# A change to a kernel

A Trainium2 kernel in raw Bass. Each change is traced through the code before it is run; then its result is given, and at the end why.

## The inputs

The reference program's inputs, by name, type and shape:

~~~text
x: float32 [50000, 128]
src: int32 [12500]
dst: int32 [12500]
edge_type_16: int32 [12500]
edge_weight: float32 [12500]
L0_gnn_pool_w: float32 [128, 128]
L0_gnn_pool_b: float32 [128]
L0_gnn_ln_pool_g: float32 [128]
L0_gnn_ln_pool_b: float32 [128]
L0_gnn_final_w: float32 [256, 128]
L0_gnn_final_b: float32 [128]
L0_gnn_ln_final_g: float32 [128]
L0_gnn_ln_final_b: float32 [128]
L0_gnn_coeff_raw: float32 []
L1_gnn_weight: float32 [9, 128, 128]
L1_gnn_comp: float32 [16, 8]
L1_gnn_bias: float32 [128]
~~~

## The kernel

This version passes the check below. Parts that the changes do not touch are left out, as marked.

~~~python
from contextlib import ExitStack
from functools import partial
import concourse.bass as bass
from concourse import mybir
P = 128
CH = 4
SRC = CH
NB = 8
REL = 16
PARTS = 3
LN_EPS = 1e-5
SKIP = 1 << 20
SLOTS = 4
TYPE_TILES = 8
LINE_BLOCKS = 4
GATHER_SLOTS = 4
OUT_LAG = 5
UNIT = 4
LEAD = 5
PAIR = 2
LATE = 8
COEF_SLOTS = 3
MASK_TILES = 14
APART_TILES = 7
APART = -3.0e38
ALU = mybir.AluOpType
ACT = mybir.ActivationFunctionType
# ... lines 28 to 32 left out
AX_X = mybir.AxisListType.X
def need(eng, sem, count):
    if isinstance(count, int) and count <= 0:
        return
    eng.wait_ge(sem, count)
class Chain:
    def __init__(self, eng, sem):
        self.eng, self.sem, self.count = eng, sem, 0
    def mark(self, ins):
        ins.then_inc(self.sem, 1)
        self.count += 1
        return self.count
    def need(self, at):
        self.eng.wait_ge(self.sem, at)
    def link(self, ins):
        self.need(self.mark(ins))
def gnn_kernel(nc, x, src_cols, dst_cols, dst_next_cols, dst_rows, dst_prev_rows, type_line,
               weight_cols, pool_w, pool_b, ln_pool_g, ln_pool_b, final_w, final_b, ln_final_g, ln_final_b,
               coeff_raw, weight, comp, bias, out):
    N, D = x.shape
    TILES = src_cols.shape[1]
    EP = TILES * P
    ROWS = CH * P
    DENSE = -(-N // ROWS)
    TAIL = (N - (DENSE - 1) * ROWS) // CH
    EDGE = -(-TILES // CH)
    GROUPS = DENSE + EDGE
    LAST_TILES = TILES - (EDGE - 1) * CH
    PAIRS = TILES // PAIR
    BLOCKS = -(-TILES // TYPE_TILES)
    LINES = -(-BLOCKS // LINE_BLOCKS)
    LINE_STEP = EDGE // 6
    TYPE_STEP = GROUPS - 13
    EDGE_ORDER = DENSE + 6
    DEGREES = TYPE_STEP - 5
    assert TILES % MASK_TILES == 0
    assert DENSE == TILES and D == P and (N - (DENSE - 1) * ROWS) % CH == 0 and TILES % PAIR == 0
    LAST_A = GROUPS + 6
    UNITS = -(-TILES // UNIT)
    LAST_C = UNITS + 2
    x1_table = nc.dram_tensor("x1_table", [N + EP, D], F32).ap()
    mask_line = nc.dram_tensor("mask_line", [1, TILES * P], U8).ap()
    apart_line = nc.dram_tensor("apart_line", [1, TILES * P], BF16).ap()
    x_dst_table = nc.dram_tensor("x_dst_table", [P, TILES * D], F32).ap()
    coef_line = nc.dram_tensor("coef_line", [TILES, NB, P], F32).ap()
    with ExitStack() as ctx:
        def sb(name, shape, dt=F32):
            return ctx.enter_context(nc.sbuf_tensor(name, shape, dt))
        def sem(name):
            return ctx.enter_context(nc.semaphore(name))
# ... lines 83 to 129 left out
        st = sb("st", [P, 8, 3 * CH + 1])
# ... lines 131 to 137 left out
        hn = work[:, 4 * CH:8 * CH, :].rearrange("p (b c) d -> p b c d", b=4)
# ... lines 139 to 142 left out
        def bias_rows(k, n):
            return y_root[0:PARTS, (12 + 2 * k) * D:(12 + 2 * k + n) * D].rearrange("p (v d) -> p v d", v=n)
        def bias_halves(k, n):
            return y_root[0:PARTS, (20 + k) * D:(20 + k) * D + n * D // 2].bitcast(BF16).rearrange("p (v d) -> p v d", v=n)
# ... lines 147 to 150 left out
        sums = agg_now[:, :, 0:UNIT, :]
        y_rows = work[:, 0:2 * UNIT, :].rearrange("p (b t) d -> p b t d", b=2)
        ps = ctx.enter_context(nc.psum_tensor("ps", [P, 8, 512], F32))
        def banks(a, n):
            return ps[:, a:a + n, :].rearrange("p b n -> p (b n)")
        XT, H = banks(0, 2), [banks(2, 1), banks(3, 1)]
        VT, HE, PT = banks(4, 1), ps[:, 5, 0:D], ps[:, 5, D:2 * D]
        Y = [banks(6, 1), banks(7, 1)]
        HALF = NB // 2
        DT = banks(1, 1)
        GT, GX, MT, ST = banks(4, 1), [banks(k, 1) for k in (4, 5, 0, 1)], [banks(2, 1), banks(3, 1)], [banks(6, 1), banks(7, 1)]
        TY = banks(5, 1)
        names = ("first_in", "pool_in", "rest_in", "coeff_in", "e_weight_in", "vectors_in", "bases_in", "rows_of_dst_in", "index_in", "edges_in", "mask_made", "mask_stored",
                 "types_in", "comp_in", "types_cast", "types_t", "onehot_made", "onehot_pe", "onehot_copied", "line_pe", "line_made", "const_ready", "ident_ready", "scat_ready",
                 "setup_dve", "bases_dve", "base_sums", "bases_ready", "soft_dve", "soft_act", "pe_a", "act_a", "pe_b", "pe_e", "act_h", "dve_q", "act_q",
                 "dve_t", "dve_te", "pool_b", "apart_stored", "agg_ready", "act_e", "scaled", "e_ready", "dve_v", "dve_x", "act_x", "dve_o", "pe_c", "pe_cp", "act_c", "dve_scan", "pe_d",
                 "act_y", "act_o", "dve_own", "deg_dve", "deg_pe", "root_centred", "col_sums", "root_ready", "c_own", "pe_g", "act_g",
                 "dve_prod", "pe_m", "dve_y", "dve_sum", "pe_s", "dve_r", "act_r", "act_out")
        S = {n: sem(n) for n in names}
        def sems(name, n):
            return [sem(f"{name}{j}") for j in range(n)]
        rows_in, dst_in, src_in = sems("rows_in", SLOTS), sems("dst_in", SLOTS), sems("src_in", SLOTS)
        dst_stored = sems("dst_stored", SLOTS)
        x1_stored, x1_scattered, out_stored = sems("x1_stored", 2), sems("x1_scattered", LEAD), sems("out_stored", 2)
        x1_in, out_scattered = sems("x1_in", GATHER_SLOTS), sems("out_scattered", SLOTS)
        line_stored, coefs_in = sems("line_stored", LINES), sems("coefs_in", COEF_SLOTS)
        masks_in, apart_in = sems("masks_in", TILES // MASK_TILES), sems("apart_in", 2)
        full = (DENSE - 1) * ROWS
        x_groups, x1_groups, out_groups = (
            t[0:full, :].rearrange("(g p c) d -> g p (c d)", p=P, c=CH) for t in (x, x1_table, out))
        x_tail, x1_tail, out_tail = (t[full:N, :].rearrange("(p c) d -> p (c d)", c=CH) for t in (x, x1_table, out))
        W_TOP, W_POOL, W_BOT, W_ROOT, W_BASE = 0, 1, 2, 3, 4
        GAM_F, BET_F, GAM_P, BET_P = 3, 4, 5, 6
        N_CONST = 10
        X1_ACT = CH - 1
        def tiles_in(q):
            return min(UNIT, TILES - q * UNIT)
        def products_upto(q, h, j):
            pairs = tiles_in(q) // PAIR
            return q * (UNIT // PAIR) * 2 + h * pairs + j + 1
        def line_of(c, k):
            r, rest = divmod(c - TYPE_STEP - 2 - k, LINE_STEP)
            return r if rest == 0 and 0 <= r < LINES else None
        def blocks_of(r):
            return range(r * LINE_BLOCKS, min((r + 1) * LINE_BLOCKS, BLOCKS))
        def tiles_of(block):
            return min(TYPE_TILES, TILES - block * TYPE_TILES)
        RES, TOP, ROOT, EDG = 0, CH, 2 * CH, 3 * CH
        def cols(a, b):
            return slice(a * D, b * D)
        def is_group(c, k):
            return 0 <= c - k < GROUPS
        def is_dense(c, k):
            return 0 <= c - k < DENSE
        def is_tile(c, k):
            return 0 <= c - LATE - k < TILES
        def since(c, first, every):
            assert (c - first) % every == 0
            return (c - first) // every
        def x1_tile(g, m):
            return x1[:, g % 2, m, :] if g < DENSE else agg_all[:, (g - DENSE) * CH + m, :]
        block = ctx.enter_context(nc.Block(no_gpsimd_drain=True))
        @block.sync
        def _(sp):
            def load(c):
                g, slot = c, c % SLOTS
                flat = rows[:, slot, 0:CH, :].rearrange("p c d -> p (c d)")
                if c == DENSE - 1:
                    into, of = flat[0:TAIL], x_tail
                elif c < DENSE:
                    into, of = flat, x_groups[g]
                elif c == GROUPS - 1:
                    into, of = flat[:, 0:LAST_TILES * D], x_dst_table[:, (g - DENSE) * CH * D:TILES * D]
                else:
                    into, of = flat, x_dst_table[:, bass.ds((g - DENSE) * CH * D, CH * D)]
                sp.dma_start(into, of).then_inc(rows_in[slot], 16)
# ... lines 227 to 236 left out
            def apart_load(k):
                need(sp, S["dve_scan"], (k - 1) * APART_TILES)
                part = slice(k * APART_TILES * P, (k + 1) * APART_TILES * P)
                sp.dma_start(apart[:, k % 2, :], apart_line[:, part].broadcast_to([P, APART_TILES * P])) \
                    .then_inc(apart_in[k % 2], 16)
            def since_apart(c):
                k, rest = divmod(c - LATE - 6, APART_TILES)
                return k + 1 if rest == 0 and 0 <= k and (k + 1) * APART_TILES < TILES else None
            def coef_load(q):
                r = q * PAIR // (TYPE_TILES * LINE_BLOCKS)
                sp.wait_ge(line_stored[r], 16 * len(blocks_of(r)))
                used = q - COEF_SLOTS
                if used >= 0:
                    sp.wait_ge(S["dve_prod"], products_upto(used * PAIR // UNIT, 1, used % (UNIT // PAIR)))
                sp.dma_start(coefs[:, q % COEF_SLOTS, :, :, :].rearrange("p t b e -> p (t b e)"),
                             coef_line[q * PAIR:(q + 1) * PAIR].rearrange("(o t) b e -> o (t b e)", o=1)
                             .broadcast_to([P, PAIR * NB * P])).then_inc(coefs_in[q % COEF_SLOTS], 16)
            def step(s):
                c = s
                b = c % 2
                if c == 2:
                    sp.wait_ge(S["mask_made"], 2)
                    sp.dma_start(apart_line.rearrange("o (t e) -> (o t) e", e=P), apart_rows[:, :]).then_inc(S["apart_stored"], 16)
                    sp.dma_start(mask_line.rearrange("o (t e) -> (o t) e", e=P), same_rows[:, :]).then_inc(S["mask_stored"], 16)
                if c == 4:
                    sp.wait_ge(S["apart_stored"], 16)
                    apart_load(0)
                    sp.wait_ge(S["mask_stored"], 16)
# ... lines 265 to 278 left out
                if is_group(c, -1) and c + 1 >= SLOTS:
                    sp.wait_ge(S["dve_v"], s - 2)
                    load(c + 1)
                k = since_apart(c)
                if k is not None:
                    apart_load(k)
                if c == 24:
                    sp.dma_start(w_cen[:, W_BASE:W_BASE + NB, :], weight[0:NB].rearrange("b k n -> k b n")) \
                        .then_inc(S["bases_in"], 16)
                if c == 26:
                    sp.dma_start(types_i[:, :], type_line.rearrange("o (t e) -> (o t) e", e=P)) \
                        .then_inc(S["types_in"], 16)
                    sp.wait_ge(S["const_ready"], N_CONST)
                if 28 <= c < 28 + TYPE_TILES:
                    k = c - 28
                    sp.dma_start(comp_blocks[k * REL:(k + 1) * REL, k * NB:(k + 1) * NB], comp) \
                        .then_inc(S["comp_in"], 16)
                if is_dense(c, 4):
                    sp.wait_ge(S["act_x"], s - 3)
                    sp.wait_ge(S["dve_x"], s - 3)
                    b_ = x1[:, b, :, :].rearrange("p c d -> p (c d)")
                    tail = c - 4 == DENSE - 1
                    sp.dma_start(x1_tail if tail else x1_groups[s - 4], b_[0:TAIL] if tail else b_) \
                        .then_inc(x1_stored[b], 16)
                if is_dense(c, 7):
                    sp.wait_ge(S["dve_o"], s - 6)
                    b_ = outb[:, b, :, :].rearrange("p c d -> p (c d)")
                    tail = c - 7 == DENSE - 1
                    sp.dma_start(out_tail if tail else out_groups[s - 7], b_[0:TAIL] if tail else b_) \
                        .then_inc(out_stored[b], 16)
                r = line_of(c, 5)
                if r is not None:
                    sp.wait_ge(S["line_made"], r + 1)
                    for j, k in enumerate(blocks_of(r)):
                        n = tiles_of(k)
# ... lines 314 to 322 left out
        def _(pool):
# ... lines 324 to 342 left out
            def indirect(*args):
                return pool.indirect_dma_start(*args, bounds_check=last_node, oob_is_err=False)
            def by(columns, t):
                return bass.IndirectOffsetOnAxis(ap=columns[:, t:t + 1].bitcast(U32), axis=0)
            def gather(rows_of, table, columns, t):
                return pool.indirect_dma_start(rows_of, None, table, by(columns, t))
            def gather_src(t):
                slot = t % SLOTS
                gather(rows[:, slot, SRC, :], x[:, :], src_i, t).then_inc(src_in[slot], 16)
            def gather_dst(t):
                slot = t % SLOTS
                indirect(x_dst[:, slot, :], None, x[:, :], by(dst_i, t)).then_inc(dst_in[slot], 16)
            def scale_src(t):
                slot = t % SLOTS
                pool.wait_ge(src_in[slot], 16 * (t // SLOTS + 1))
                r = rows[:, slot, SRC, :]
                pool.tensor_tensor(r, r, e_scale[:, t:t + 1].broadcast_to([P, D]), ALU.mult).then_inc(S["scaled"], 1)
            def step(s):
                b = s % 2
                if s == 3:
                    pool.wait_ge(S["vectors_in"], 16 * 4)
                if is_dense(s, 3):
                    pool.wait_ge(S["dve_t"], s - 2)
                    h = hn[:, (s - 3) % SLOTS, :, :]
                    pool.tensor_tensor(h, h, vec_raw[:, BET_F:BET_F + 1, :].broadcast_to([P, CH, D]),
                                       ALU.add).then_inc(S["pool_b"], 1)
                if is_tile(s, -3):
                    t = s + 3 - LATE
                    if t >= SLOTS:
                        pool.wait_ge(dst_stored[t % SLOTS], 16 * since(t, t % SLOTS, SLOTS))
                    gather_dst(t)
                if is_tile(s, -1):
                    if s + 1 == LATE:
                        pool.wait_ge(S["e_ready"], 1)
                    scale_src(s + 1 - LATE)
                if is_tile(s, -3):
                    need(pool, S["pe_a"], s)
                    gather_src(s + 3 - LATE)
                if is_group(s, 4) and not is_dense(s, 4):
                    d = s - 4 - DENSE
                    n = LAST_TILES if s - 4 == GROUPS - 1 else CH
                    if d == 0:
                        pool.wait_ge(S["scat_ready"], 1)
                        for j in range(2):
                            pool.wait_ge(x1_stored[j], 16 * (DENSE // 2))
                    pool.wait_ge(S["act_x"], s - 3)
                    pool.wait_ge(S["dve_x"], s - 3)
                    for m in range(n):
                        pool.indirect_dma_start(x1_table[:, :], by(scat_x, d * CH + m), x1_tile(s - 4, m), None) \
                            .then_inc(x1_scattered[d % LEAD], 16)
            for s in range(LAST_A + 1):
                step(s)
            for j in range(LEAD):
                tiles = sum(min(CH, TILES - d * CH) for d in range(j, EDGE, LEAD))
                pool.wait_ge(x1_scattered[j], 16 * tiles)
            for j in range(2):
                pool.wait_ge(out_stored[j], 16 * (DENSE // 2))
            def gather_x1(q):
                slot = q % GATHER_SLOTS
                for n in range(tiles_in(q)):
                    gather(gathered[:, slot * UNIT + n, :], x1_table[0:N, :], src_i, q * UNIT + n) \
                        .then_inc(x1_in[slot], 16)
            for q in range(GATHER_SLOTS - 1):
                gather_x1(q)
            def step_c(s):
                ahead, done = s + GATHER_SLOTS - 1, s - OUT_LAG
                if ahead < UNITS:
                    need(pool, S["pe_g"], s)
                    gather_x1(ahead)
                if 0 <= done < UNITS:
                    pool.wait_ge(S["act_out"], done + 1)
                    for n in range(tiles_in(done)):
                        indirect(out[:, :], by(scat_i, done * UNIT + n), out_tiles[:, done % SLOTS * UNIT + n, :], None) \
                            .then_inc(out_scattered[done % SLOTS], 16)
            for s in range(UNITS + OUT_LAG):
                step_c(s)
            for j in range(SLOTS):
                pool.wait_ge(out_scattered[j], 16 * sum(tiles_in(q) for q in range(j, UNITS, SLOTS)))
        @block.tensor
        def _(pe):
            pe.wait_ge(S["ident_ready"], 1)
            pe.wait_ge(S["const_ready"], N_CONST)
            def step(s):
                c = s
                slot, b = c % SLOTS, c % 2
                if c == 5:
                    pe.wait_ge(S["root_ready"], 2)
                def turned():
                    if is_group(c, 5):
                        pe.wait_ge(S["act_x"], s - 4)
                        pe.wait_ge(S["dve_x"], s - 4)
                        need(pe, S["act_c"], s - 5)
                        for m in range(CH):
                            last = pe.transpose(VT[:, cols(m, m + 1)], x1_tile(c - 5, m), ident[:, :])
                        last.then_inc(S["pe_c"], 1)
                def root_bias():
                    if is_group(c, 6):
                        if is_dense(c, 8):
                            pe.wait_ge(S["dve_o"], s - 7)
                        elif c >= 8:
                            pe.wait_ge(S["act_o"], s - 7 - DENSE)
                        pe.matmul(Y[b], ones3[:, :], root_bias3[:, :], start=True, stop=False, skip_group_check=True)
                def rooted():
                    if is_group(c, 6):
                        pe.wait_ge(S["act_c"], s - 5)
                        for m in range(CH):
                            last = pe.matmul(Y[b][:, cols(m, m + 1)], x1T[:, b, m, :], w_cen[:, W_ROOT, :],
                                             start=False, stop=True, skip_group_check=True)
                        last.then_inc(S["pe_d"], 1)
                def rows_turned():
                    if is_group(c, 0):
                        need(pe, S["act_a"], s)
                        pe.wait_ge(rows_in[slot], 16 * since(c + SLOTS, slot, SLOTS))
                        if is_tile(c, 0):
                            pe.wait_ge(S["scaled"], s + 1 - LATE)
                        for m in range(CH + 1 if is_tile(c, 0) else CH):
                            last = pe.transpose(XT[:, cols(m, m + 1)], rows[:, slot, m, :], ident[:, :])
                        last.then_inc(S["pe_a"], 1)
                def first_bias():
                    if c == 1:
                        pe.wait_ge(S["setup_dve"], 1)
                    if is_group(c, 1):
                        need(pe, S["dve_t"], s - 2)
                        if is_group(c, 3) and not is_dense(c, 3):
                            pe.wait_ge(S["dve_v"], s - 2)
                        pe.matmul(H[1 - b], ones3[:, :], bias3[:, :], start=True, stop=False, skip_group_check=True)
                def first_layer():
                    if is_group(c, 1):
                        pe.wait_ge(S["act_a"], s)
                        if not is_dense(c, 1):
                            pe.wait_ge(S["agg_ready"], c - DENSE)
                        for m in range(CH):
                            last = pe.matmul(H[1 - b][:, cols(m, m + 1)], xT[:, 1 - b, m, :], w_cen[:, W_TOP, :],
                                             start=False, stop=is_dense(c, 1), skip_group_check=True)
                            if not is_dense(c, 1):
                                last = pe.matmul(H[1 - b][:, cols(m, m + 1)], agg_all[:, (c - 1 - DENSE) * CH + m, :],
                                                 w_cen[:, W_BOT, :], start=False, stop=True, skip_group_check=True)
                        last.then_inc(S["pe_b"], 1)
                def pooled_turned():
                    if is_tile(c, 4):
                        pe.wait_ge(S["dve_scan"], s - LATE - 3)
                    if is_tile(c, 2):
                        pe.wait_ge(S["dve_te"], s - LATE - 1)
                    if is_tile(c, 3):
                        pe.wait_ge(S["dve_te"], s - LATE - 2)
                        pe.transpose(PT, pooled[:, 1 - b, :], ident[:, :]).then_inc(S["pe_cp"], 1)
                def pooled_layer():
                    if is_tile(c, 2):
                        pe.wait_ge(S["dve_te"], s - LATE - 1)
                    if is_tile(c, 4):
                        pe.wait_ge(S["dve_scan"], s - LATE - 3)
                    if is_tile(c, 1):
                        if c == LATE + 1:
                            pe.wait_ge(S["setup_dve"], 3)
                        pe.matmul(HE, ones3[:, :], pool_bias3[:, :], start=True, stop=False, skip_group_check=True)
                        pe.matmul(HE, xT[:, 1 - b, SRC, :], w_cen[:, W_POOL, :],
                                  start=False, stop=True, skip_group_check=True).then_inc(S["pe_e"], 1)
# ... lines 500 to 517 left out
                if c == TYPE_STEP:
                    pe.wait_ge(S["types_cast"], 1)
                    pe.wait_ge(S["dve_scan"], TILES)
                    pe.transpose(TY[:, 0:TILES], types_f[:, :], ident[0:TILES, 0:TILES]).then_inc(S["types_t"], 1)
                r = line_of(c, 0)
# ... lines 523 to 540 left out
            def ends():
                pe.wait_ge(S["deg_dve"], 1)
                pe.matmul(DT[0:1, 0:TILES], seg[:, 1, P - 1:P], ident[0:TILES, 0:TILES], start=True, stop=True)
                pe.matmul(DT[0:1, P:P + TILES], seg[:, 2, P - 1:P], ident[0:TILES, 0:TILES], start=True, stop=True) \
                    .then_inc(S["deg_pe"], 1)
            def carries():
                pe.wait_ge(S["deg_dve"], 2)
                pe.matmul(DT[0:TILES, 0:1], carry[0:1, 2, 0:TILES], one[0:1, 0:1], start=True, stop=True) \
                    .then_inc(S["deg_pe"], 1)
            def to_columns():
                pe.wait_ge(S["deg_dve"], 3)
                pe.transpose(DT[:, 0:TILES], seg[:, 4, :], ident[0:TILES, 0:TILES]).then_inc(S["deg_pe"], 1)
            def root_column_sums():
                pe.wait_ge(S["root_centred"], 1)
                pe.matmul(GT[:, 0:D], ones_sq[:, :], w_cen[:, W_ROOT, :], start=True, stop=True) \
                    .then_inc(S["col_sums"], 1)
            def base_column_sums(h):
                pe.wait_ge(S["bases_dve"], (h + 1) * NB // 4)
                pe.wait_ge(S["deg_dve"], 4)
                need(pe, S["bases_ready"], h)
                half = w_cen[:, W_BASE + h * NB // 2:W_BASE + (h + 1) * NB // 2, :].rearrange("p m d -> p (m d)")
                pe.matmul(DT, ones_sq[:, :], half, start=True, stop=True).then_inc(S["base_sums"], 1)
# ... lines 563 to 567 left out
            pe.wait_ge(S["deg_dve"], 4)
            pe.wait_ge(S["dve_o"], DENSE)
            pe.wait_ge(S["dve_scan"], TILES)
            pe.wait_ge(S["dve_t"], GROUPS)
            pe.wait_ge(S["line_made"], LINES)
            pe.wait_ge(S["act_a"], GROUPS)
            pe.wait_ge(S["bases_ready"], 2)
            def turned_rows(q):
                slot = q % GATHER_SLOTS
                bank = GX[q % len(GX)]
                if q >= len(GX):
                    pe.wait_ge(S["dve_prod"], products_upto(q - len(GX), 1, UNIT // PAIR - 1))
                pe.wait_ge(x1_in[slot], 16 * UNIT * (q // GATHER_SLOTS) + 16 * tiles_in(q))
                for n in range(tiles_in(q)):
                    last = pe.transpose(bank[:, cols(n, n + 1)], gathered[:, slot * UNIT + n, :], ident[:, :])
                last.then_inc(S["pe_g"], 1)
# ... lines 584 to 608 left out
        def _(act):
            vectors = (final_b, bias, pool_b, ln_final_g, ln_final_b, ln_pool_g, ln_pool_b)
            def vector_in(v, landed):
                act.dma_start(vec_raw[:, v, :], vectors[v].broadcast_to([P, D])).then_inc(landed, 16)
            act.dma_start(soft[:, 0:1], coeff_raw.broadcast_to([P, 1])).then_inc(S["coeff_in"], 16)
            vector_in(0, S["first_in"])
            vector_in(1, S["rest_in"])
# ... lines 616 to 621 left out
            def softplus():
                act.wait_ge(S["soft_dve"], 1)
                nc.scalar.activation(soft[:, 2:3], soft[:, 1:2], ACT.Exp, scale=-1.0).then_inc(S["soft_act"], 1)
                act.wait_ge(S["soft_act"], 1)
                nc.scalar.activation(soft[:, 3:4], soft[:, 2:3], ACT.Ln, bias=1.0).then_inc(S["soft_act"], 1)
                nc.scalar.activation(soft[:, 6:7], soft[:, 2:3], ACT.Sqrt)
            def later_loads():
                act.dma_start(dst_n[:, :], dst_next_cols).then_inc(S["edges_in"], 16)
            def step(s):
                c = s
                b = c % 2
                def squared(bank, kind):
                    for m in range(CH):
                        last = nc.scalar.activation(junk[:, kind * CH + m, :], bank[:, cols(m, m + 1)], ACT.Square,
                                                    accum_out=power[:, b, 1, TOP + kind * CH + m:TOP + kind * CH + m + 1])
                    return last
                def turned():
                    if is_group(c, 5):
                        act.wait_ge(S["pe_c"], s - 4)
                        need(act, S["pe_d"], s - 6)
                        nc.scalar.copy(x1T[:, 1 - b, :, :].rearrange("p c d -> p (c d)"), VT).then_inc(S["act_c"], 1)
                def roots():
                    if 2 <= c <= GROUPS + 3:
                        act.wait_ge(S["dve_q"], s - 1)
                        if is_group(c, 5):
                            act.wait_ge(S["act_x"], s - 4)
                        nc.scalar.activation(st[:, 7, :], st[:, 6, :], ACT.Sqrt, scale=float(D)).then_inc(S["act_q"], 1)
                def rooted():
                    if is_dense(c, 6):
                        act.wait_ge(S["pe_d"], s - 5)
                        squared(Y[b], 1).then_inc(S["act_y"], 1)
                    elif is_group(c, 6):
                        act.wait_ge(S["pe_d"], s - 5)
                        if c - 6 - DENSE == EDGE - 4:
                            act.wait_ge(S["onehot_pe"], LINES)
                        nc.scalar.copy(y_root[:, bass.ds((s - 6 - DENSE) * CH * D, CH * D)], Y[b]) \
                            .then_inc(S["act_o"], 1)
                def first_layer():
                    if is_group(c, 4):
                        act.wait_ge(S["act_q"], s - 1)
                        if is_dense(c, 4):
                            need(act, S["pe_c"], s - 5)
                        else:
                            act.wait_ge(S["pe_b"], s - 3)
                        if is_dense(c, 4) and is_dense(c, 6):
                            act.wait_ge(x1_stored[b], 16 * since(c, 4 + b, 2))
                        for m in range(X1_ACT):
                            last = nc.scalar.activation(x1_tile(c - 4, m), hn[:, (c - 4) % SLOTS, m, :], ACT.Copy,
                                                        scale=st[:, 7, RES + m:RES + m + 1])
                        last.then_inc(S["act_x"], 1)
                def squares():
                    if is_group(c, 1):
                        act.wait_ge(S["pe_b"], s)
                        squared(H[1 - b], 0).then_inc(S["act_h"], 1)
                def pooled_squares():
                    if is_tile(c, 1):
                        act.wait_ge(S["pe_e"], s - LATE)
                        nc.scalar.activation(junk[:, 2 * CH, :], HE, ACT.Square, accum_out=power[:, b, 1, EDG:EDG + 1]) \
                            .then_inc(S["act_e"], 1)
                def rows_turned():
                    if is_group(c, 0):
                        act.wait_ge(S["pe_a"], s + 1)
                        need(act, S["pe_b"], s - 1)
                        if is_tile(c, 2):
                            act.wait_ge(S["pe_e"], s - LATE - 1)
                        n = CH + 1 if is_tile(c, 0) else CH
                        nc.scalar.copy(xT[:, b, 0:n, :].rearrange("p c d -> p (c d)"), XT[:, cols(0, n)]) \
                            .then_inc(S["act_a"], 1)
                def aggregates():
                    if is_group(c, 0) and not is_dense(c, 0):
                        d = c - DENSE
                        upto = min((d + 1) * CH, TILES)
                        act.wait_ge(S["dve_scan"], min(upto + 1, TILES))
                        if d == 0:
                            act.wait_ge(S["vectors_in"], 16 * 4)
                        line = agg_line[:, d * CH * P:upto * P]
                        nc.scalar.activation(line, line, ACT.Relu, bias=edge_beta[:, 0:1]).then_inc(S["agg_ready"], 1)
                aggregates()
                if c < EDGE_ORDER:
# ... lines 701 to 716 left out
                if r is not None:
                    act.wait_ge(S["line_pe"], r + 1)
                    if r == 0:
                        for j in range(2):
                            act.wait_ge(out_stored[j], 16 * (DENSE // 2))
                    if r >= 2:
                        act.wait_ge(line_stored[r - 2], 16 * len(blocks_of(r - 2)))
# ... lines 724 to 731 left out
            def step_c(s):
                c = s
                if 0 <= c - 3 < UNITS:
                    q = c - 3
                    act.wait_ge(S["dve_r"], q + 1)
                    need(act, S["act_out"], q)
                    nc.scalar.activation(st[:, 7, 0:UNIT], st[:, 6, 0:UNIT], ACT.Sqrt, scale=float(D)).then_inc(S["act_r"], 1)
                    act.wait_ge(S["act_r"], q + 1)
                    if q >= SLOTS:
# ... lines 741 to 748 left out
        def _(dve):
# ... lines 750 to 753 left out
            def centre(to, of, mean):
                n = to.shape[1]
                own.link(dve.tensor_reduce(mean, of, AX_X, ALU.add))
                own.link(dve.tensor_scalar(mean, mean, 1.0 / D, None, ALU.mult))
                own.mark(dve.tensor_tensor(to, of, mean.unsqueeze(2).broadcast_to([P, n, D]), ALU.subtract))
# ... lines 759 to 761 left out
            def split_bias(n):
                whole, less, last = (bias_rows(k, n) for k in range(3))
                high, mid = (bias_halves(k, n) for k in range(2))
                own.link(dve.tensor_copy(high, whole))
                own.link(dve.scalar_tensor_tensor(less, high, part_mask[0:PARTS, 0, 1:2], whole, ALU.mult, ALU.add))
                own.link(dve.tensor_copy(mid, less))
                own.link(dve.scalar_tensor_tensor(last, mid, part_mask[0:PARTS, 0, 2:3], less, ALU.mult, ALU.add))
                return last
# ... lines 770 to 778 left out
            def edge_scale():
                dve.wait_ge(S["soft_act"], 2)
                dve.wait_ge(S["e_weight_in"], 16)
                own.link(dve.tensor_scalar(soft[:, 5:6], soft[:, 0:1], 0.0, soft[:, 3:4], ALU.max, ALU.add))
                dve.tensor_scalar(e_scale[:, :], e_weight[:, :], soft[:, 5:6], 1.0, ALU.mult, ALU.add) \
                    .then_inc(S["e_ready"], 1)
            def mask():
                dve.wait_ge(S["rows_of_dst_in"], 16 * 2)
                dve.tensor_tensor(same_rows[:, :], d_cur[:, :], d_prev[:, :], ALU.is_equal).then_inc(S["mask_made"], 1)
                dve.wait_ge(S["mask_made"], 1)
                dve.tensor_scalar(apart_rows[:, :], same_rows[:, :], -1.0, -APART, ALU.add, ALU.mult) \
                    .then_inc(S["mask_made"], 1)
            def pool_bias():
                centre(vec_cen[:, 2:3, :], vec_raw[:, 2:3, :], row_mean[:, 14:15])
                own.need(own.count)
                own.link(dve.tensor_copy(bias_rows(0, 1)[:, 0, :], vec_cen[0:PARTS, 2, :]))
            def pool_bias_split():
                dve.tensor_copy(pool_bias3[:, :], split_bias(1)[:, 0, :]).then_inc(S["setup_dve"], 1)
            def pool_weights():
                dve.wait_ge(S["pool_in"], 16 * 2)
                own.link(dve.tensor_reduce(row_mean[:, 1:2], w_raw[:, 1:2, :], AX_X, ALU.add))
                own.link(dve.tensor_scalar(row_mean[:, 1:2], row_mean[:, 1:2], 1.0 / D, None, ALU.mult))
                dve.tensor_tensor(w_cen[:, 1:2, :], w_raw[:, 1:2, :], row_mean[:, 1:2].unsqueeze(2).broadcast_to([P, 1, D]),
                                  ALU.subtract).then_inc(S["setup_dve"], 1)
            same, pos, run, deg = (seg[:, k, :] for k in (0, 1, 2, 3))
            def runs_in_rows():
                own.link(dve.tensor_tensor(same, d_cur[:, :], d_prev[:, :], ALU.is_equal))
                own.mark(dve.tensor_tensor_scan(run, same, same, 1.0, ALU.mult, ALU.min))
                own.link(dve.tensor_copy(deg, same))
                own.link(dve.memset(deg[:, 0:1], 0.0))
                dve.tensor_tensor_scan(pos, deg, deg, 0.0, ALU.mult, ALU.add).then_inc(S["deg_dve"], 1)
            def bottom_and_root():
                dve.wait_ge(S["rest_in"], 16 * 3)
                dve.wait_ge(S["ident_ready"], 1)
                own.link(dve.tensor_tensor(w_raw[:, W_ROOT, :], w_raw[:, W_ROOT, :], ident[:, :], ALU.add))
                centre(vec_cen[:, 1:2, :], vec_raw[:, 1:2, :], row_mean[:, 13:14])
                own.link(dve.tensor_reduce(row_mean[:, W_BOT:W_ROOT + 1], w_raw[:, W_BOT:W_ROOT + 1, :], AX_X, ALU.add))
                own.link(dve.tensor_scalar(row_mean[:, W_BOT:W_ROOT + 1], row_mean[:, W_BOT:W_ROOT + 1], 1.0 / D, None,
                                           ALU.mult))
                dve.tensor_tensor(w_cen[:, W_BOT:W_ROOT + 1, :], w_raw[:, W_BOT:W_ROOT + 1, :],
                                  row_mean[:, W_BOT:W_ROOT + 1].unsqueeze(2).broadcast_to([P, 2, D]),
                                  ALU.subtract).then_inc(S["root_centred"], 1)
            def root_bias():
                own.need(own.count)
                own.link(dve.tensor_copy(bias_rows(0, 1)[:, 0, :], vec_cen[0:PARTS, 1, :]))
                dve.tensor_copy(root_bias3[:, :].rearrange("p (c d) -> p c d", c=CH),
                                split_bias(1).broadcast_to([PARTS, CH, D])).then_inc(S["root_ready"], 1)
            def root_without_mean():
                dve.wait_ge(S["col_sums"], 1)
                root = w_cen[:, W_ROOT, :]
                dve.scalar_tensor_tensor(root, GT[:, 0:D], -1.0 / D, root, ALU.mult, ALU.add).then_inc(S["root_ready"], 1)
            def tile_ends():
                dve.wait_ge(S["deg_pe"], 1)
                own.mark(dve.tensor_scalar(carry[:, 0, 0:TILES], DT[0:1, 0:TILES], 1.0, None, ALU.add))
                own.link(dve.tensor_copy(carry[:, 1, 0:TILES], DT[0:1, P:P + TILES]))
                dve.tensor_tensor_scan(carry[:, 2, 1:TILES], carry[:, 1, 0:TILES - 1], carry[:, 0, 0:TILES - 1], 0.0,
                                       ALU.mult, ALU.add).then_inc(S["deg_dve"], 1)
            def inverse_degrees():
                dve.wait_ge(S["deg_pe"], 2)
                own.link(dve.tensor_copy(carry_col[:, :], DT[0:TILES, 0:1]))
                own.link(dve.scalar_tensor_tensor(pos, run, carry_col[:, 0:1], pos, ALU.mult, ALU.add))
                own.link(dve.tensor_scalar(deg, pos, 1.0, None, ALU.add))
                dve.reciprocal(seg[:, 4, :], deg).then_inc(S["deg_dve"], 1)
            def degree_columns():
                dve.wait_ge(S["deg_pe"], 3)
                dve.tensor_copy(inv_deg[:, :], DT[:, 0:TILES]).then_inc(S["deg_dve"], 1)
            def scatter_rows():
                dve.wait_ge(S["index_in"], 16 * 2)
                dve.wait_ge(S["edges_in"], 16)
                own.link(dve.tensor_tensor(same_next[:, :], dst_i[:, :], dst_n[:, :], ALU.is_equal))
                own.link(dve.scalar_tensor_tensor(scat_i[:, :], same_next[:, :], float(SKIP), dst_i[:, :],
                                                  ALU.mult, ALU.add))
                dve.tensor_tensor(scat_x[:, :], scat_i[:, :], spare_rows[:, :], ALU.min) \
                    .then_inc(S["scat_ready"], 1)
            def bases(a, b):
                dve.wait_ge(S["bases_in"], 16)
                some = w_cen[:, W_BASE + a:W_BASE + b, :]
                mean = row_mean[:, 4 + a:4 + b]
                own.link(dve.tensor_reduce(mean, some, AX_X, ALU.add))
                own.link(dve.tensor_scalar(mean, mean, 1.0 / D, None, ALU.mult))
                dve.tensor_tensor(some, some, mean.unsqueeze(2).broadcast_to([P, b - a, D]), ALU.subtract) \
                    .then_inc(S["bases_dve"], 1)
            def bases_without_mean(h):
                dve.wait_ge(S["base_sums"], h + 1)
                half = w_cen[:, W_BASE + h * NB // 2:W_BASE + (h + 1) * NB // 2, :].rearrange("p m d -> p (m d)")
                dve.scalar_tensor_tensor(half, DT, -1.0 / D, half, ALU.mult, ALU.add).then_inc(S["bases_ready"], 1)
            def edge_columns():
                pool_weights()
                scatter_rows()
            def root_and_scale():
                root_without_mean()
                edge_scale()
            def types_to_float():
                dve.wait_ge(S["types_in"], 16)
                dve.tensor_copy(types_f[:, :], types_i[:, :]).then_inc(S["types_cast"], 1)
            def one_hot():
                dve.wait_ge(S["types_t"], 1)
                dve.tensor_tensor(onehot.rearrange("p (t r) -> p t r", r=REL),
                                  TY[:, 0:TILES].unsqueeze(2).broadcast_to([P, TILES, REL]),
                                  rel_row[:, :].unsqueeze(1).broadcast_to([P, TILES, REL]), ALU.is_equal) \
                    .then_inc(S["onehot_made"], 1)
            def one_hot_rows(r):
                if r == 0:
                    for j in range(SLOTS):
                        dve.wait_ge(dst_stored[j], 16 * len(range(j, TILES, SLOTS)))
                dve.wait_ge(S["onehot_pe"], r + 1)
                need(dve, S["line_pe"], r)
                n = len(blocks_of(r)) * P
                k = tiles_of(blocks_of(r)[-1]) * REL
                dve.tensor_copy(onehot_t[0:k, 0:n], TY[0:k, 0:n]).then_inc(S["onehot_copied"], 1)
            def early():
                mask()
                bottom_and_root()
            def hot_and_degrees():
                one_hot()
                degree_columns()
# ... lines 895 to 901 left out
            def moments(a, b, par):
                at = own.mark(dve.tensor_tensor(st[:, 0, a:b], bn[:, a:b, 1], bn[:, a:b, 4], ALU.subtract))
                own.mark(dve.tensor_tensor(power[:, par, 1, a:b], bn[:, a:b, 2], bn[:, a:b, 5], ALU.add))
                return at
            def spread(a, b):
                return own.mark(dve.scalar_tensor_tensor(st[:, 2, a:b], st[:, 0, a:b], 0.25 * D, st[:, 0, a:b],
                                                         ALU.mult, ALU.mult))
            def variance(a, b, par):
                return own.mark(dve.scalar_tensor_tensor(st[:, 5, a:b], power[:, par, 1, a:b], D * LN_EPS, st[:, 2, a:b],
                                                         ALU.add, ALU.add))
            def step(s):
# ... lines 913 to 917 left out
                def stats_of(m):
                    if fresh:
                        own.mark(dve.bn_stats(bn[:, RES + m, :], hn[:, (c - 3) % SLOTS, m, :]))
# ... lines 921 to 924 left out
                def residual():
                    if fresh:
                        if is_dense(c, 3):
                            dve.wait_ge(S["pool_b"], s - 2)
                        h = hn[:, (c - 3) % SLOTS, :, :].rearrange("p c d -> p (c d)")
                        dve.scalar_tensor_tensor(h, h if is_dense(c, 3) else H[1 - b], 0.0,
                                                 rows[:, (c - 3) % SLOTS, 0:CH, :].rearrange("p c d -> p (c d)"),
                                                 ALU.max, ALU.add).then_inc(S["dve_v"], 1)
                if stats:
                    own.need(first)
                    spread_at = spread(RES, TOP)
                residual()
                def variances():
                    if not stats:
                        return
                    if is_group(c, 2):
                        dve.wait_ge(S["act_h"], s - 1)
                    if is_dense(c, 7):
                        dve.wait_ge(S["act_y"], s - 6)
                    if is_tile(c, 2):
                        dve.wait_ge(S["act_e"], s - LATE - 1)
                    own.need(spread_at)
                    return variance(RES, EDG + 1, 1 - b)
                def inverses(at):
                    if stats:
                        own.need(at)
                        dve.reciprocal(st[:, 6, :], st[:, 5, :]).then_inc(S["dve_q"], 1)
                def scanned():
                    if is_tile(c, 4):
                        t = c - LATE - 4
                        if t % APART_TILES == 0:
                            dve.wait_ge(apart_in[t // APART_TILES % 2], 16 * (t // APART_TILES // 2 + 1))
                        dve.wait_ge(S["pe_cp"], t + 1)
                        need(dve, S["dve_scan"], t)
                        before = 0.0 if t == 0 else agg_line[:, bass.ds(t * P - 1, 1)]
                        dve.tensor_tensor_scan(agg_line[:, bass.ds(t * P, P)],
                                               apart[:, t // APART_TILES % 2, bass.ds(t % APART_TILES * P, P)],
                                               PT, before, ALU.add, ALU.max).then_inc(S["dve_scan"], 1)
                def roots_ready():
                    if stats:
                        dve.wait_ge(S["act_q"], s - 1)
                def pooled_scaled():
                    if is_tile(c, 2):
                        need(dve, S["pe_cp"], s - LATE - 3)
                        dve.scalar_tensor_tensor(pooled[:, b, :], HE, st[:, 7, EDG:EDG + 1],
                                                 vec_raw[:, GAM_P, :], ALU.mult, ALU.mult).then_inc(S["dve_te"], 1)
                def scaled():
                    if is_group(c, 2):
                        for m in range(CH):
                            h = H[b][:, cols(m, m + 1)]
                            last = dve.scalar_tensor_tensor(hn[:, (c - 2) % SLOTS, m, :] if is_dense(c, 2) else h, h,
                                                            st[:, 7, TOP + m:TOP + m + 1], vec_raw[:, GAM_F, :],
                                                            ALU.mult, ALU.mult)
                            if m < CH - 1:
                                own.mark(last)
                        last.then_inc(S["dve_t"], 1)
                def dense_out():
                    if is_dense(c, 7):
                        if c >= 9:
                            dve.wait_ge(out_stored[b], 16 * since(c, 8 - b, 2))
                        dve.tensor_tensor(outb[:, b, :, :], Y[1 - b].rearrange("p (c d) -> p c d", c=CH),
                                          st[:, 7, ROOT:ROOT + CH].unsqueeze(2).broadcast_to([P, CH, D]), ALU.mult) \
                            .then_inc(S["dve_o"], 1)
                def edge_beta_added():
                    if is_group(c, 2) and not is_dense(c, 2):
                        h = H[b].rearrange("p (c d) -> p c d", c=CH)
                        dve.wait_ge(S["dve_t"], s - 1)
                        own.mark(dve.tensor_tensor(
                            h, h, vec_raw[:, BET_F:BET_F + 1, :].broadcast_to([P, CH, D]), ALU.add))
                def first_layer():
                    if is_group(c, 4):
                        if is_dense(c, 4):
                            need(dve, S["pe_c"], s - 5)
                        else:
                            dve.wait_ge(S["pe_b"], s - 3)
                        if is_dense(c, 4) and is_dense(c, 6):
                            dve.wait_ge(x1_stored[b], 16 * since(c, 4 + b, 2))
                        for m in range(X1_ACT, CH):
                            last = dve.tensor_scalar(x1_tile(c - 4, m), hn[:, (c - 4) % SLOTS, m, :],
                                                     st[:, 7, RES + m:RES + m + 1], None, ALU.mult)
                            if m < CH - 1:
                                own.mark(last)
                        last.then_inc(S["dve_x"], 1)
                def residual_ready():
                    if fresh:
                        own.need(read_at)
                        dve.wait_ge(S["dve_v"], s - 2)
                if c < EDGE_ORDER:
                    at = variances()
                    residual_ready()
                    stats_of(0)
                    inverses(at)
# ... lines 1017 to 1051 left out
            def step_c(s):
# ... lines 1053 to 1097 left out
                if last_unit:
                    own.need(at)
                    need(dve, S["act_r"], q)
                    dve.reciprocal(st[:, 6, 0:n_q], st[:, 5, 0:n_q]).then_inc(S["dve_r"], 1)
                for j in range(1, UNIT // PAIR):
                    product(1, j)
# ... lines 1104 to 1116 left out
def kernel(x, src, dst, edge_type_16, edge_weight, L0_gnn_pool_w, L0_gnn_pool_b, L0_gnn_ln_pool_g,
# ... lines 1118 to 1123 left out
    N, E = x.shape[0], src.shape[0]
    tiles = -(-E // P)
    def line(a, fill, extra=0):
        return np.concatenate([a, np.full(tiles * P + extra - E, fill, a.dtype)])
    def by_tile(a):
        return np.ascontiguousarray(a.reshape(tiles, P).T)
# ... lines 1130 to 1146 left out
    for name, a in arrays.items():
# ... lines 1148 to 1150 left out
        aps[name] = nc.dram_tensor(f"in_{name}", a.shape, mybir.dt.from_np(a.dtype), kind="ExternalInput").ap()
    aps["out"] = nc.dram_tensor("out_rows", x.shape, F32, kind="ExternalOutput").ap()
# ... lines 1153 to 1156 left out
~~~

## The check

Each version is built for the chip and then run in the instruction-level simulator with its race detector on. The run must end, and the outputs must be finite and agree with the reference within bounds. A version can fail by a data race, a semaphore race, a deadlock, NaN or inf, wrong values, a read of memory that it has not written, or a refusal by the build. The simulator fills memory that was never written with NaN and refuses most reads of bytes that still belong to an earlier tile.

## Change 1, to the kernel above

~~~diff
--- before.py
+++ after.py
@@ -163,7 +163,7 @@
         names = ("first_in", "pool_in", "rest_in", "coeff_in", "e_weight_in", "vectors_in", "bases_in", "rows_of_dst_in", "index_in", "edges_in", "mask_made", "mask_stored",
                  "types_in", "comp_in", "types_cast", "types_t", "onehot_made", "onehot_pe", "onehot_copied", "line_pe", "line_made", "const_ready", "ident_ready", "scat_ready",
                  "setup_dve", "bases_dve", "base_sums", "bases_ready", "soft_dve", "soft_act", "pe_a", "act_a", "pe_b", "pe_e", "act_h", "dve_q", "act_q",
-                 "dve_t", "dve_te", "pool_b", "apart_stored", "agg_ready", "act_e", "scaled", "e_ready", "dve_v", "dve_x", "act_x", "dve_o", "pe_c", "pe_cp", "act_c", "dve_scan", "pe_d",
+                 "dve_t", "dve_te", "pool_b", "apart_stored", "agg_ready", "act_e", "scaled", "e_ready", "dve_v", "dve_x", "pool_x", "act_x", "dve_o", "pe_c", "pe_cp", "act_c", "dve_scan", "pe_d",
                  "act_y", "act_o", "dve_own", "deg_dve", "deg_pe", "root_centred", "col_sums", "root_ready", "c_own", "pe_g", "act_g",
                  "dve_prod", "pe_m", "dve_y", "dve_sum", "pe_s", "dve_r", "act_r", "act_out")
         S = {n: sem(n) for n in names}
@@ -295,7 +295,7 @@
                         .then_inc(S["comp_in"], 16)
                 if is_dense(c, 4):
                     sp.wait_ge(S["act_x"], s - 3)
-                    sp.wait_ge(S["dve_x"], s - 3)
+                    sp.wait_ge(S["pool_x"], s - 3)
                     b_ = x1[:, b, :, :].rearrange("p c d -> p (c d)")
                     tail = c - 4 == DENSE - 1
                     sp.dma_start(x1_tail if tail else x1_groups[s - 4], b_[0:TAIL] if tail else b_) \
@@ -357,6 +357,16 @@
                 pool.wait_ge(src_in[slot], 16 * (t // SLOTS + 1))
                 r = rows[:, slot, SRC, :]
                 pool.tensor_tensor(r, r, e_scale[:, t:t + 1].broadcast_to([P, D]), ALU.mult).then_inc(S["scaled"], 1)
+            def fourth_x1(s):
+                c, b = s, s % 2
+                if is_dense(c, 4):
+                    pool.wait_ge(S["act_q"], s - 1)
+                    need(pool, S["pe_c"], s - 5)
+                    if is_dense(c, 6):
+                        pool.wait_ge(x1_stored[b], 16 * since(c, 4 + b, 2))
+                    pool.tensor_tensor(x1_tile(c - 4, X1_ACT), hn[:, (c - 4) % SLOTS, X1_ACT, :],
+                                       st[:, 7, RES + X1_ACT:RES + X1_ACT + 1].broadcast_to([P, D]), ALU.mult) \
+                        .then_inc(S["pool_x"], 1)
             def step(s):
                 b = s % 2
                 if s == 3:
@@ -378,6 +388,7 @@
                 if is_tile(s, -3):
                     need(pool, S["pe_a"], s)
                     gather_src(s + 3 - LATE)
+                fourth_x1(s)
                 if is_group(s, 4) and not is_dense(s, 4):
                     d = s - 4 - DENSE
                     n = LAST_TILES if s - 4 == GROUPS - 1 else CH
@@ -386,7 +397,7 @@
                         for j in range(2):
                             pool.wait_ge(x1_stored[j], 16 * (DENSE // 2))
                     pool.wait_ge(S["act_x"], s - 3)
-                    pool.wait_ge(S["dve_x"], s - 3)
+                    pool.wait_ge(S["dve_x"], s - 3 - DENSE)
                     for m in range(n):
                         pool.indirect_dma_start(x1_table[:, :], by(scat_x, d * CH + m), x1_tile(s - 4, m), None) \
                             .then_inc(x1_scattered[d % LEAD], 16)
@@ -430,7 +441,10 @@
                 def turned():
                     if is_group(c, 5):
                         pe.wait_ge(S["act_x"], s - 4)
-                        pe.wait_ge(S["dve_x"], s - 4)
+                        if is_dense(c, 5):
+                            pe.wait_ge(S["pool_x"], s - 4)
+                        else:
+                            pe.wait_ge(S["dve_x"], s - 4 - DENSE)
                         need(pe, S["act_c"], s - 5)
                         for m in range(CH):
                             last = pe.transpose(VT[:, cols(m, m + 1)], x1_tile(c - 5, m), ident[:, :])
@@ -643,6 +657,8 @@
                 def roots():
                     if 2 <= c <= GROUPS + 3:
                         act.wait_ge(S["dve_q"], s - 1)
+                    if is_dense(c, 5):
+                        act.wait_ge(S["pool_x"], s - 4)
                         if is_group(c, 5):
                             act.wait_ge(S["act_x"], s - 4)
                         nc.scalar.activation(st[:, 7, :], st[:, 6, :], ACT.Sqrt, scale=float(D)).then_inc(S["act_q"], 1)
@@ -992,13 +1008,8 @@
                         own.mark(dve.tensor_tensor(
                             h, h, vec_raw[:, BET_F:BET_F + 1, :].broadcast_to([P, CH, D]), ALU.add))
                 def first_layer():
-                    if is_group(c, 4):
-                        if is_dense(c, 4):
-                            need(dve, S["pe_c"], s - 5)
-                        else:
-                            dve.wait_ge(S["pe_b"], s - 3)
-                        if is_dense(c, 4) and is_dense(c, 6):
-                            dve.wait_ge(x1_stored[b], 16 * since(c, 4 + b, 2))
+                    if is_group(c, 4) and not is_dense(c, 4):
+                        dve.wait_ge(S["pe_b"], s - 3)
                         for m in range(X1_ACT, CH):
                             last = dve.tensor_scalar(x1_tile(c - 4, m), hn[:, (c - 4) % SLOTS, m, :],
                                                      st[:, 7, RES + m:RES + m + 1], None, ALU.mult)
~~~

### Trace

1. Hunks in order.
 - a. `names` gains `"pool_x"`, one more semaphore.
 - b. SP's dense x1 store waits `pool_x` instead of `dve_x`, threshold `s - 3`.
 - c. Pool gains `fourth_x1`: a multiply of hn column `X1_ACT` (3) by a column of `st[:, 7, :]` into `x1_tile(c - 4, 3)`, incrementing `pool_x`.
 - d. Pool's `step` calls it after `gather_src` and before the scatter.
 - e. Pool's scatter waits `dve_x` at `s - 3 - DENSE`.
 - f. PE's `turned` waits `pool_x` at `s - 4` when dense, otherwise `dve_x` at `s - 4 - DENSE`.
 - g. ACT's `roots` gains two lines, `if is_dense(c, 5):` and a `pool_x` wait. The lines after them keep their indentation.
 - h. DVE's `first_layer` now runs only for edge groups. The dense waits on `pe_c` and `x1_stored` leave it.

2. Hunk a: the dictionary `S` is made from `names`, so `S["pool_x"]` exists. The printed tuple holds about 75 names and the lists add a few dozen semaphores. The Trainium skill gives 256 per NeuronCore, so one more is small growth.

3. Hunk b: at s = 4 the store waits `act_x >= 1` and `pool_x >= 1`. `pool_x` counts one per dense group, from s = 4 to s = DENSE + 3. At s = DENSE + 3 the wait is DENSE, and the count can reach DENSE. The numbers agree, provided the producer runs.

4. Hunk c, operands. `x1_tile(c - 4, X1_ACT)` for a dense group is `x1[:, g % 2, 3, :]`, shape [P, D], and `hn[:, (c - 4) % SLOTS, 3, :]` is [P, D]. The third operand is `st[:, 7, 3:4].broadcast_to([P, D])`, the same form as `e_scale[:, t:t + 1].broadcast_to([P, D])` in `scale_src`, on the same engine. `st` is made by `sb`, so it is in SBUF, as hn is through `work`; the rule against GpSimd touching PSUM is not involved. Legality closes on those lines.

5. Hunk c, waits. At s = 4: `act_q >= 3`; `need(pool, S["pe_c"], -1)` returns without a wait; `is_dense(4, 6)` is false. At s = 6: `act_q >= 5`, `pe_c >= 1`, and `x1_stored[0] >= 16 * since(6, 4, 2)` = 16, one store from that buffer. This matches the waits taken out of DVE. The hn slot is filled by the chain that ends in `dve_v`, and the row of `st` by the Sqrt that increments `act_q`. Everything therefore hangs on who increments `act_q`, and when.

6. Hunk g, who increments `act_q`. The text now reads:
 `if 2 <= c <= GROUPS + 3:` / `act.wait_ge(S["dve_q"], s - 1)`
 `if is_dense(c, 5):` / `act.wait_ge(S["pool_x"], s - 4)` / `if is_group(c, 5): act.wait_ge(S["act_x"], s - 4)` / `nc.scalar.activation(st[:, 7, :], st[:, 6, :], ACT.Sqrt, ...).then_inc(S["act_q"], 1)`.
 The activation is at the indentation of the `pool_x` wait, so it belongs to `if is_dense(c, 5):`. Does that matter? Before, the Sqrt ran for c = 2, 3, 4, ..., GROUPS + 3, one per step, so after step c the count was c - 1. Now it runs for c with 0 <= c - 5 < DENSE, that is c = 5 to DENSE + 4.

7. First trips by hand on ACT.
 - c = 2: waits `dve_q >= 1`, issues no Sqrt, `act_q` = 0.
 - c = 3: waits `dve_q >= 2`, no Sqrt, `act_q` = 0.
 - c = 4: waits `dve_q >= 3`, no Sqrt, `act_q` = 0.
 - c = 5: needs `pool_x >= 1` and `act_x >= 1` before its first Sqrt.

8. Who can supply `pool_x >= 1`? Only `fourth_x1`, first at s = 4, after `pool.wait_ge(S["act_q"], 3)`. At that point three Sqrts are required, and the earliest would come at c = 5, 6 and 7. The first of them waits for `pool_x`. Pool waits for ACT and ACT waits for Pool.

9. Who can supply `act_x >= 1`? ACT's own `first_layer` at c = 4, which begins `act.wait_ge(S["act_q"], s - 1)`, i.e. 3. ACT's stream would stop there on a count that only its own later instructions could raise. The order of the calls inside ACT's `step` is partly left out, but no order within step 4 helps: `roots` at c = 4 holds no Sqrt.

10. DVE side: `roots_ready` does `dve.wait_ge(S["act_q"], s - 1)` under `stats`. The line that sets `stats` is left out. ACT's `dve_q >= s - 1` from c = 2 fits a start at step 2, where DVE would wait for `act_q >= 1` and stop. ACT would then stop at c = 3 on `dve_q >= 2`, since DVE has given only 1. If `stats` started otherwise, steps 8 and 9 still close the cycle.

11. Could another line increment `act_q`? Within the printed code the only `then_inc(S["act_q"], 1)` is in `roots`; the later phase uses `act_r`. The left-out lines are not guessed at, but the diff touches no such increment, and the passing counts of s - 1 per step were already met exactly by that one Sqrt per step, so a further increment would have no place.

12. Tail of the same hunk: for c from DENSE + 5 to GROUPS + 3 no Sqrt would be issued either, so edge groups would wait for an `act_q` never reached. That is a second face of the same fault, met much later.

13. Hunks e and f: DVE's remaining `dve_x` increments are one per edge group. At s = DENSE + 4 the scatter waits `dve_x >= 1`, given by DVE in its step DENSE + 4. PE at c = DENSE + 5 waits 1 too, and at c = GROUPS + 4 it waits GROUPS - DENSE = EDGE. The counts agree.

14. Hunk h: the loop over m = 3 keeps `last` bound, and `pe_b >= s - 3` stays. The removed dense `pe_c` and `x1_stored` waits reappear in `fourth_x1`. DVE's writes into dense x1 are gone, so nothing there needs them.

15. Does anything fail before the stall? The new Pool write never issues, since its wait on `act_q` is never met; a race on x1 or `st` from it is therefore not reached. Pool's scatters, the stores and later phases lie behind the same stall.

16. Weighing: the Pool transfer itself is counted consistently, but the Sqrt has fallen under `is_dense(c, 5)`. The waits at steps 2 to 4 for `act_q` of 1 to 3 have no producer, on every schedule. The forecast is a deadlock in the first few steps, with ACT, DVE and Pool held on one another.

Verdict before the run: it deadlocks (chance of passing: 2 in 100).

### Result

The version deadlocked.

~~~text
DeadlockException: Deadlock detected!
simulate(): machine quiescent with 34 timeline(s) still parked — deadlock:
  core 0 I-12225: parked on SemWait { wait: SyncWait { sync_type: semaphore, id: 136, ant_name: Some("act_q"), wait_mode: sem_ge_imm, wait_value: Some(1), wait_reg: None }, receive_overhead_ns: 7 }
  core 0 I-1319: parked on SemWait { wait: SyncWait { sync_type: semaphore, id: 137, ant_name: Some("dve_t"), wait_mode: sem_ge_imm, wait_value: Some(1), wait_reg: None }, receive_overhead_ns: 35 }
[cut]
~~~

## Trying a fix

Steps 6 and 10 found it: `act_q` at 1 is DVE's `roots_ready` wait in step 2, without a Sqrt behind it; `dve_t` at 1 fits Pool's step 3, downstream. The message is cut. The Sqrt must leave `if is_dense(c, 5):`, keeping Pool's read guarded.

~~~diff
--- before.py
+++ after.py
@@ -658,6 +658,6 @@
                     if 2 <= c <= GROUPS + 3:
                         act.wait_ge(S["dve_q"], s - 1)
-                    if is_dense(c, 5):
-                        act.wait_ge(S["pool_x"], s - 4)
+                        if is_dense(c, 5):
+                            act.wait_ge(S["pool_x"], s - 4)
                         if is_group(c, 5):
                             act.wait_ge(S["act_x"], s - 4)
~~~

The Sqrt again runs once per step from 2 to GROUPS + 3, so `act_q` reaches s - 1. At c = 5 ACT waits for Pool's step 4, which needs only `act_q` 3. That wait also protects `st` and, through `act_q`, the hn slot. The risk is Pool's step 7: `fourth_x1` follows the `e_ready` wait, whose producer is called in left-out lines, and a late call would close a new cycle. The printed counts favour a pass. Chance of passing: 82 in 100.

The patched version passed the check.

The run confirms that the Sqrt's place was the fault, and clears the forecast's `e_ready` worry, which rested on left-out lines, for the simulator; the patched version was not run on a chip. The patch cures and keeps the Pool transfer. "needs only `act_q` 3" is false: Pool's step 4 also waits for `dve_t` 2. Naming DVE rests on the left-out `stats` line; PE's `first_bias` at c = 3 also waits for `dve_t` 1.

## Why change 1 failed

The deciding rule, Python's block structure plus a count that nobody raises, comes from the code: a line belongs to the nearest block header above it that is indented less, here an `if`. Before the change the Sqrt stood under `if 2 <= c <= GROUPS + 3:` alone, so each step from 2 to GROUPS + 3 raised `act_q` once. A chip would hang too: the Trainium skill's hang guide names unsatisfiable semaphore waits as a cause.

The trace in hindsight. The forecast was right. Step 6 decided it, by reading the activation as part of `if is_dense(c, 5):`; step 7 counted the missing Sqrts, and step 10 reached the first wait on that count. Step 10 rested on the left-out line that sets `stats`; the parked value fits its assumed start at step 2. Step 11 rested partly on inference about left-out lines; the parked wait settles that nothing raised the count even once. Step 12's second face, no Sqrt from DENSE + 5 on, lies in the same lines, and the patched version does not have it. The counts of steps 3, 5 and 13 hold.

To carry over. When a block header is inserted above existing lines in Python kernel code, or indentation changes there, check which header now owns every unchanged line beneath it, and recount the increments of any semaphore raised there from the first trip.
